# A change to a kernel

A Trainium2 kernel in Tile for eight cores. Each change is traced through the code before it is run; then its result is given, and at the end why.

## The inputs

From the reference program:

~~~python
kernel_name = 'mk_adaln_d1_jaxref_r4_cf851a'
_drawn_inputs = setup_float32
def setup_float32(seed: int=0):
    np.random.seed(seed)
    _w = jnp.asarray
    def _L0_attn_setup():
        import jax, jax.numpy as jnp
        import numpy as np
        B, SQ, H = (2, 512, 512)
        NH = 16
        HN = H // NH
        key = jax.random.key(0)
        ks = jax.random.split(key, 6)
        query = jax.random.normal(ks[0], (B, SQ, H), dtype=jnp.float32)
        k_in = jax.random.normal(ks[1], (B, SQ, H), dtype=jnp.float32)
        v_in = jax.random.normal(ks[2], (B, SQ, H), dtype=jnp.float32)
        Wqkv = jax.random.normal(ks[3], (3 * H, H), dtype=jnp.float32) * (1.0 / np.sqrt(H))
        Wproj = jax.random.normal(ks[4], (H, H), dtype=jnp.float32) * (1.0 / np.sqrt(H))
        bproj = jnp.zeros((H,), dtype=jnp.float32)
        return {'query': query, 'key': k_in, 'value': v_in, 'Wqkv': Wqkv, 'Wproj': Wproj, 'bproj': bproj}
    _L0_attn_in = _L0_attn_setup()
    def _L0_ffn_setup():
        import jax, jax.numpy as jnp
        import numpy as np
        B, S, D, H = (4, 512, 512, 2048)
        def fwht(x):
            orig_shape = x.shape
            n = orig_shape[-1]
            x = x.reshape(-1, n)
            h = 1
            while h < n:
                xb = x.reshape(-1, n // (2 * h), 2, h)
                a = xb[:, :, 0, :]
                b = xb[:, :, 1, :]
                x = jnp.stack([a + b, a - b], axis=2).reshape(-1, n)
                h *= 2
            scale = jnp.asarray(1.0 / np.sqrt(n), dtype=x.dtype)
            return (x * scale).reshape(orig_shape)
        key = jax.random.key(0)
        kx, k1, k2, k3 = jax.random.split(key, 4)
        x = jax.random.normal(kx, (B, S, D), dtype=jnp.float32)
        W1 = jax.random.normal(k1, (H, D), dtype=jnp.float32) * (1.0 / np.sqrt(D))
        W2 = jax.random.normal(k2, (D, H), dtype=jnp.float32) * (1.0 / np.sqrt(H))
        W3 = jax.random.normal(k3, (H, D), dtype=jnp.float32) * (1.0 / np.sqrt(D))
        return {'x': x, 'W1': W1, 'W2': W2, 'W3': W3}
    _L0_ffn_in = _L0_ffn_setup()
    _L0_c = _w((lambda *s: np.random.randn(*s).astype(np.float32) * 0.05)(2, 512))
    _L0_wmod = _w((lambda *s: np.random.randn(*s).astype(np.float32) * 0.05)(512, 6 * 512) * 512 ** (-0.5))
    _d = {'L0_attn_query': _L0_attn_in['query'], 'L0_attn_key': _L0_attn_in['key'], 'L0_attn_value': _L0_attn_in['value'], 'L0_attn_Wqkv': _L0_attn_in['Wqkv'], 'L0_attn_Wproj': _L0_attn_in['Wproj'], 'L0_attn_bproj': _L0_attn_in['bproj'], 'L0_ffn_W1': _L0_ffn_in['W1'], 'L0_ffn_W2': _L0_ffn_in['W2'], 'L0_ffn_W3': _L0_ffn_in['W3'], 'L0_c': _L0_c, 'L0_wmod': _L0_wmod}
    _x0 = _d['L0_attn_query']
    _d['L0_attn_query'] = jax.random.normal(jax.random.fold_in(jax.random.key(0), 1), (2, 2048, 512), dtype=_x0.dtype)
    del _x0
    return _d
def setup_float32(seed=0):
    import zlib
    import numpy as np
    out = dict(_drawn_inputs(seed))
    spreads = {'L0_attn_bproj': (0.0, 1.191)}
    factors = {'L0_attn_Wqkv': 3.951, 'L0_attn_Wproj': 3.93}
    for name, (base, spread) in spreads.items():
        noise = np.random.default_rng([zlib.crc32(name.encode()), seed]).standard_normal(out[name].shape)
        drawn = base * np.exp(spread * noise) if base else spread * noise
        out[name] = jnp.asarray(drawn.astype(out[name].dtype))
    for name, factor in factors.items():
        out[name] = (out[name] * factor).astype(out[name].dtype)
    return out
def setup_inputs():
    return {k: jnp.asarray(v).astype(jnp.bfloat16) for k, v in setup_float32(0).items()}
~~~

## The kernel

This version passes the check below.

~~~python
import numpy as np
import ml_dtypes
import concourse.bass as bass
import concourse.tile as tile
from concourse import mybir
BF = mybir.dt.bfloat16
F32 = mybir.dt.float32
AF = mybir.ActivationFunctionType
ALU = mybir.AluOpType
ET = mybir.EngineType
GROUPS = [list(range(8))]
NORM = 1.0 / float(np.sqrt(32.0))
SHIFT = 62.0
EPS = 1e-5
def input_shard_spec():
    eight = ("core_a", "core_b", "hbm")
    return {
        "L0_ffn_W1": (eight, None),
        "L0_ffn_W3": (eight, None),
        "L0_ffn_W2": (eight, None),
        "L0_attn_Wproj": (eight, None),
    }
def _hadamard(n):
    h = np.ones((1, 1), np.float32)
    while h.shape[0] < n:
        h = np.block([[h, h], [h, -h]])
    return h
def kernel(tc, ins, outs):
    nc = tc.nc
    out = outs[0]
    x = ins["L0_attn_query"]
    xf = x[:, :, :].rearrange("b t d -> (b t) d")
    wqkv = ins["L0_attn_Wqkv"]
    wmod = ins["L0_wmod"]
    cin = ins["L0_c"]
    ident_d = nc.inline_tensor(np.eye(128, dtype=np.float32).astype(ml_dtypes.bfloat16), "ident_const")
    had_d = nc.inline_tensor(_hadamard(128).astype(ml_dtypes.bfloat16), "had_const")
    pid = nc.partition_id()
    b_own = pid // 4
    half = (pid // 2) % 2
    par = pid % 2
    import contextlib
    with contextlib.ExitStack() as st:
        const = st.enter_context(tc.sbuf_pool(name="const", bufs=1))
        work = st.enter_context(tc.sbuf_pool(name="work", bufs=2))
        ppool = st.enter_context(tc.sbuf_pool(name="ppool", bufs=2))
        psum = st.enter_context(tc.psum_pool(name="psum", bufs=1))
        xb = [const.tile([128, 8, 512], BF, name=f"xb{i}", tag="og", bufs=2) for i in range(2)]
        wm = [const.tile([128, 4, 512], BF, name=f"wm{i}", tag="fw", bufs=2) for i in range(2)]
        wmr = const.tile([128, 4, 256], BF, name="wmr")
        call = const.tile([12, 128], BF, name="call")
        ident = const.tile([128, 128], BF, name="ident")
        had = const.tile([128, 128], BF, name="had")
        bp = const.tile([1, 512], BF, name="bp")
        xr = const.tile([128, 4, 512], BF, name="xr")
        def load_x(j):
            nc.scalar.dma_start(
                out=xb[j // 2][:, 4 * (j % 2) : 4 * (j % 2) + 4, :],
                in_=xf[bass.ds(b_own * 2048 + 512 * j, 512), :].rearrange("(n p) d -> p n d", p=128),
            )
        load_x(0)
        nc.sync.dma_start(out=call[0:4, :], in_=cin[bass.ds(b_own, 1), :].rearrange("b (k p) -> (b k) p", p=128))
        nc.sync.dma_start(out=call[4:12, :], in_=cin[:, :].rearrange("b (k p) -> (b k) p", p=128))
        for i in range(2):
            nc.scalar.dma_start(
                out=wm[i][:], in_=wmod[:, 512 * i : 512 * i + 512].rearrange("(k p) n -> p k n", p=128)
            )
        nc.gpsimd.dma_start(out=ident[:], in_=ident_d[:, :])
        nc.gpsimd.dma_start(out=had[:], in_=had_d[:, :])
        load_x(1)
        load_x(2)
        load_x(3)
        WT = const.tile([128, 4, 4, 96], BF, name="WT")
        base = (half * 8 + par) * 96
        for i in range(4):
            nc.sync.dma_start_transpose(out=WT[:, :, i, :], in_=wqkv[bass.ds(base + 192 * i, 96), :])
        mhalf = const.tile([128, 4], F32, name="mhalf")
        nc.vector.memset(mhalf[:], -0.5)
        Vaug = const.tile([128, 16, 4, 33], BF, name="Vaug")
        nc.vector.memset(Vaug[:, :, :, 32:33], 1.0)
        ones = const.tile([1, 128], BF, name="ones")
        nc.vector.memset(ones[:], 1.0)
        hT = const.tile([128, 16, 4, 128], BF, name="hT")
        mv = const.tile([128, 16, 2], F32, name="mv")
        KT = const.tile([128, 2048], BF, name="KT")
        QT = const.tile([128, 2048], BF, name="QT")
        def ln_chunk(j):
            xc = xb[j // 2][:, 4 * (j % 2) : 4 * (j % 2) + 4, :]
            xn = work.tile([128, 4, 512], BF, name="xn")
            stt = work.tile([128, 4, 6], F32, name="stt")
            for t in range(4):
                n = 4 * j + t
                nc.vector.bn_stats(stt[:, t, :], xc[:, t, :])
                nc.vector.bn_aggr(mv[:, n, :], stt[:, t, :])
            ve = work.tile([128, 4], F32, name="ve")
            rs = work.tile([128, 4], F32, name="rs")
            nc.vector.tensor_scalar(ve[:], mv[:, 4 * j : 4 * j + 4, 1], EPS, None, op0=ALU.add)
            nc.gpsimd.tensor_tensor(rs[:], ve[:], mhalf[:], ALU.pow)
            for t in range(4):
                n = 4 * j + t
                eng = nc.gpsimd if t % 2 else nc.vector
                eng.tensor_scalar(
                    xn[:, t, :], xc[:, t, :], mv[:, n, 0:1], rs[:, t : t + 1], op0=ALU.subtract, op1=ALU.mult
                )
            nc.sync.dma_start_transpose(
                out=hT[:, 4 * j : 4 * j + 4, :, :].rearrange("p t c k -> p (t c) k"),
                in_=xn[:].rearrange("p t d -> p (t d)"),
            )
        th = const.tile([12, 128], F32, name="th")
        nc.scalar.activation(out=th[:], in_=call[:], func=AF.Tanh, scale=0.5)
        sl = const.tile([12, 128], F32, name="sl")
        slb = const.tile([12, 128], BF, name="slb")
        nc.vector.scalar_tensor_tensor(sl[:], th[:], 1.0, call[:], op0=ALU.add, op1=ALU.mult)
        nc.vector.tensor_scalar(slb[:], sl[:], 0.5, None, op0=ALU.mult)
        ps_c = psum.tile([128, 12], BF, name="ps_c", tag="M", bufs=2)
        nc.tensor.transpose(ps_c[:], slb[:], ident[0:12, 0:12])
        sT = const.tile([128, 12], BF, name="sT")
        nc.vector.tensor_copy(sT[:], ps_c[:])
        ps_m = psum.tile([128, 8], F32, name="ps_m", tag="M", bufs=2)
        for m in range(8):
            for k in range(4):
                nc.tensor.matmul(
                    ps_m[:, m : m + 1], wm[m // 4][:, k, 128 * (m % 4) : 128 * (m % 4) + 128], sT[:, k : k + 1], start=(k == 0), stop=(k == 3)
                )
        sa_bf = const.tile([128, 4], BF, name="sa_bf")
        ca1 = const.tile([128, 4], F32, name="ca1")
        nc.vector.tensor_copy(sa_bf[:], ps_m[:, 0:4])
        nc.vector.tensor_scalar(ca1[:], ps_m[:, 4:8], 1.0, None, op0=ALU.add)
        WR = const.tile([128, 4, 3, 128], BF, name="WR")
        for t in range(3):
            nc.gpsimd.tensor_copy(
                WR[:, :, t, :].rearrange("p c (i d) -> p c i d", i=4), WT[:, :, :, 32 * t : 32 * t + 32]
            )
        WS = const.tile([128, 4, 3, 128], BF, name="WS")
        for ch in range(4):
            nc.vector.tensor_scalar(
                WS[:, ch, :, :].rearrange("p a b -> p (a b)"),
                WR[:, ch, :, :].rearrange("p a b -> p (a b)"),
                ca1[:, ch : ch + 1],
                None,
                op0=ALU.mult,
            )
        ps_b = psum.tile([128, 2], F32, name="ps_b", tag="M", bufs=2)
        for o, t in ((0, 0), (1, 2)):
            for ch in range(4):
                nc.tensor.matmul(
                    ps_b[:, o : o + 1], WR[:, ch, t, :], sa_bf[:, ch : ch + 1], start=(ch == 0), stop=(ch == 3)
                )
        qvb = const.tile([128, 2], F32, name="qvb")
        nc.vector.tensor_copy(qvb[:], ps_b[:])
        ln_chunk(0)
        W13s = const.tile([128, 2, 4, 256], BF, name="W13s")
        W2s = const.tile([128, 16, 64], BF, name="W2s")
        Wps = const.tile([128, 4, 64], BF, name="Wps")
        W13 = const.tile([128, 8, 2, 4, 256], BF, name="W13")
        W2g = const.tile([128, 8, 16, 64], BF, name="W2g")
        PM = const.tile([128, 8, 512], BF, name="PM")
        pms = const.tile([128, 512], BF, name="pms")
        ga = const.tile([128, 512], F32, name="ga")
        gb = const.tile([128, 512], F32, name="gb")
        cb1 = const.tile([128, 512], F32, name="cb1")
        sb = const.tile([128, 512], F32, name="sb")
        def broadcast(dst, src, pattern="R p f -> S p R f", stream=None):
            with tc.collective(replica_groups=GROUPS, shared_outs=[dst], sems=1, stream=stream) as cc:
                inc = cc.remote_dma_broadcast_einops(dst, src, remote_sem=cc.sems[0], repeat=pattern)
                cc.wait_inc(cc.sems[0], inc, acquire=[dst])
        def weights_load():
            nc.gpsimd.dma_start(
                out=wmr[:], in_=wmod[:, bass.ds(pid * 256 + 1024, 256)].rearrange("(k p) n -> p k n", p=128)
            )
            nc.gpsimd.dma_start(out=bp[:], in_=ins["L0_attn_bproj"][:].unsqueeze(0))
            for b in range(2):
                nc.gpsimd.dma_start(
                    out=xr[64 * b : 64 * b + 64, :, :],
                    in_=x[b, :, :].rearrange("(J S t) d -> S t J d", J=4, S=8)[bass.ds(pid, 1), :, :, :].rearrange(
                        "s t J d -> (s t) J d"
                    ),
                )
            nc.sync.dma_start_transpose(out=Wps[:], in_=ins["L0_attn_Wproj"][:, :])
            nc.sync.dma_start_transpose(out=W2s[:], in_=ins["L0_ffn_W2"][:, :])
            nc.sync.dma_start_transpose(out=W13s[:, 0], in_=ins["L0_ffn_W1"][:, :])
            nc.sync.dma_start_transpose(out=W13s[:, 1], in_=ins["L0_ffn_W3"][:, :])
        def weights_prep():
            srep = const.tile([128, 4, 2, 64], BF, name="srep")
            for k in range(4):
                nc.gpsimd.tensor_copy(srep[:, k, 0, :], sT[:, 4 + k : 5 + k].to_broadcast([128, 64]))
                nc.gpsimd.tensor_copy(srep[:, k, 1, :], sT[:, 8 + k : 9 + k].to_broadcast([128, 64]))
            ps_r = psum.tile([128, 256], F32, name="ps_r", tag="M", bufs=2)
            for k in range(4):
                nc.tensor.matmul(ps_r[:], srep[:, k, :, :], wmr[:, k, :], start=(k == 0), stop=(k == 3))
            nc.vector.tensor_copy(pms[:, 256:512], ps_r[:])
            nc.gpsimd.tensor_copy(pms[:, 0:256], Wps[:].rearrange("p a b -> p (a b)"))
            cur = W2s
            for s in range(4):
                h = 1 << s
                nxt = const.tile([128, 16, 64], BF if s == 3 else F32, name=f"fw{s}", tag="fw", bufs=2)
                cv = cur[:].rearrange("p (a two h) d -> p a two h d", two=2, h=h)
                nv = nxt[:].rearrange("p (a two h) d -> p a two h d", two=2, h=h)
                for a in range(8 // h):
                    nc.gpsimd.tensor_tensor(nv[:, a, 0], cv[:, a, 0], cv[:, a, 1], ALU.add)
                    nc.gpsimd.tensor_tensor(nv[:, a, 1], cv[:, a, 0], cv[:, a, 1], ALU.subtract)
                cur = nxt
            W2h = const.tile([128, 16, 64], BF, name="W2h")
            for hh in range(2):
                ps_h = psum.tile([128, 8, 64], F32, name="ps_h", tag="M", bufs=2)
                nc.tensor.matmul(ps_h[:], had[:], cur[:, 8 * hh : 8 * hh + 8, :], start=True, stop=True)
                nc.vector.tensor_copy(W2h[:, 8 * hh : 8 * hh + 8, :], ps_h[:])
            broadcast(PM[:], pms[:])
            broadcast(
                W13[:].rearrange("p r a b c -> p r (a b c)"), W13s[:].rearrange("p a b c -> p (a b c)")
            )
            broadcast(W2g[:].rearrange("p r a b -> p r (a b)"), W2h[:].rearrange("p a b -> p (a b)"))
            mods = PM[:, :, 256:512].rearrange("p (m h) f -> p m h f", h=2)
            def guard(dst, m):
                sg = work.tile([128, 512], F32, name="sg", tag="tA")
                d = dst[:].rearrange("p (h f) -> p h f", h=2)
                s_ = sg[:].rearrange("p (h f) -> p h f", h=2)
                nc.vector.tensor_scalar(s_, mods[:, m], 0.0, 0.5, op0=ALU.is_ge, op1=ALU.subtract)
                nc.vector.scalar_tensor_tensor(d, mods[:, m], -1.0, mods[:, m], op0=ALU.mult, op1=ALU.max)
                nc.vector.scalar_tensor_tensor(d, d, 0.25, s_, op0=ALU.max, op1=ALU.mult)
            guard(ga, 0)
            guard(gb, 3)
            nc.gpsimd.tensor_copy(sb[:].rearrange("p (h f) -> p h f", h=2), mods[:, 1])
            nc.gpsimd.tensor_scalar(
                cb1[:].rearrange("p (h f) -> p h f", h=2), mods[:, 2], 1.0, None, op0=ALU.add
            )
        def qkv_chunk(j):
            S = psum.tile([128, 3, 512], F32, name="S3", tag="S3")
            for o, t in ((0, 1), (2, 0)):
                for ch in range(4):
                    nc.tensor.matmul(
                        S[:, o, :],
                        WS[:, ch, t, :],
                        hT[:, 4 * j : 4 * j + 4, ch, :],
                        start=(ch == 0),
                        stop=(ch == 3),
                    )
            for t in range(4):
                for ch in range(4):
                    nc.tensor.matmul(
                        S[:, 1, 128 * t : 128 * t + 128],
                        hT[:, 4 * j + t, ch, :],
                        WS[:, ch, 2, :],
                        start=(ch == 0),
                        stop=(ch == 3),
                    )
            ts = slice(512 * j, 512 * j + 512)
            nc.vector.tensor_copy(KT[:, ts], S[:, 0, :])
            nc.vector.tensor_scalar(QT[:, ts], S[:, 2, :], qvb[:, 0:1], None, op0=ALU.add)
            nc.vector.tensor_copy(
                Vaug[:, 4 * j : 4 * j + 4, :, 0:32], S[:, 1, :].rearrange("p (t h d) -> p t h d", t=4, h=4)
            )
        units = [(qc, ktp, h) for qc in range(8) for ktp in range(8) for h in range(4)]
        groups = []
        i = 0
        while i < len(units):
            n = 3 if len(groups) % 2 == 0 else 2
            groups.append(units[i : i + n])
            i += n
        rstat = const.tile([128, 2, 8], F32, name="rstat")
        nc.vector.memset(rstat[:], 1.0)
        send = [const.tile([128, 8, 64], BF, name=f"send{J}") for J in range(4)]
        recv = [const.tile([128, 8, 64], BF, name=f"recv{J}") for J in range(4)]
        P_tiles = {}
        pv = {}
        def emit_qk(g):
            us = groups[g]
            S = psum.tile([128, len(us), 512], F32, name=f"S{3 - g % 2}", tag=f"S{3 - g % 2}")
            for kk in range(2):
                for u, (qc, ktp, h) in enumerate(us):
                    kt = 2 * ktp + kk
                    nc.tensor.matmul(
                        S[:, u, 256 * kk : 256 * kk + 256],
                        KT[32 * h : 32 * h + 32, 128 * kt : 128 * kt + 128],
                        QT[32 * h : 32 * h + 32, 256 * qc : 256 * qc + 256],
                        start=True,
                        stop=True,
                    )
            P = ppool.tile([128, len(us), 512], BF, name=f"P{3 - g % 2}")
            nc.scalar.activation(out=P[:], in_=S[:], func=AF.Exp, scale=NORM, bias=-SHIFT)
            P_tiles[g] = P
        def emit_pv(g):
            P = P_tiles.pop(g)
            done = None
            for u, (qc, ktp, h) in enumerate(groups[g]):
                if ktp == 0 and h == 0:
                    if done is not None:
                        finish_pv(done)
                    pv[qc] = psum.tile([128, 2, 4, 33], F32, name="PV", tag="PV")
                for kk in range(2):
                    for qb in range(2):
                        kt = 2 * ktp + kk
                        nc.tensor.matmul(
                            pv[qc][:, qb, h, :],
                            P[:, u, 256 * kk + 128 * qb : 256 * kk + 128 * qb + 128],
                            Vaug[:, kt, h, :],
                            start=(kt == 0 and h == 0 and qb == 0),
                            stop=(kt == 15 and h == 3 and qb == 1),
                            skip_group_check=True,
                        )
                if ktp == 7 and h == 3:
                    done = qc
            return done
        norm_ctx = {}
        def finish_pv(qc):
            p = pv.pop(qc)
            rl = work.tile([128, 8], F32, name="rl")
            nc.vector.reciprocal(rl[:], p[:, :, :, 32].rearrange("p a b -> p (a b)"))
            ctx = work.tile([128, 2, 4, 32], BF, name="ctx")
            nc.vector.tensor_tensor(
                ctx[:].rearrange("p a b d -> p (a b) d"),
                p[:, :, :, 0:32].rearrange("p a b d -> p (a b) d"),
                rl[:].unsqueeze(2).to_broadcast([128, 8, 32]),
                ALU.mult,
            )
            nc.vector.tensor_tensor(rstat[:, 0, :], rstat[:, 0, :], rl[:], ALU.max)
            nc.vector.tensor_tensor(rstat[:, 1, :], rstat[:, 1, :], rl[:], ALU.min)
            norm_ctx[qc] = ctx
        def finish_qc(qc):
            if qc in pv:
                finish_pv(qc)
            ctx = norm_ctx.pop(qc)
            pt = psum.tile([128, 256], BF, name="pt", tag="M", bufs=2)
            for qb in range(2):
                nc.tensor.transpose(
                    pt[:, 128 * qb : 128 * qb + 128], ctx[:, qb].rearrange("p h d -> p (h d)"), ident[:]
                )
            J = qc // 2
            nc.vector.tensor_scalar(
                send[J][:, 4 * (qc % 2) : 4 * (qc % 2) + 4, :].rearrange("p s t -> p (s t)"),
                pt[:],
                qvb[:, 1:2],
                None,
                op0=ALU.add,
            )
            if qc % 2 == 1:
                with tc.collective(replica_groups=GROUPS, shared_outs=[recv[J][:]], sems=1) as cc:
                    inc = cc.remote_dma_broadcast_einops(
                        recv[J][:], send[J][:], remote_sem=cc.sems[0], rearrange="R p S f -> S p R f"
                    )
                    cc.wait_inc(cc.sems[0], inc, acquire=[recv[J][:]])
        def ffn(J):
            m0 = psum.tile([128, 512], F32, name="m0", tag="M", bufs=2)
            for ch in range(4):
                nc.tensor.matmul(
                    m0[:],
                    recv[J][:, 2 * ch : 2 * ch + 2, :],
                    PM[:, :, 64 * ch : 64 * ch + 64],
                    start=(ch == 0),
                    stop=False,
                )
            nc.tensor.matmul(m0[:], ones[:], bp[:], start=False, stop=True)
            t0 = work.tile([128, 512], F32, name="t0", tag="tA")
            x2 = work.tile([128, 512], F32, name="x2")
            nc.vector.tensor_tensor(t0[:], m0[:], ga[:], ALU.mult)
            nc.vector.scalar_tensor_tensor(x2[:], t0[:], 2.0, xr[:, J, :], op0=ALU.mult, op1=ALU.add)
            s6 = work.tile([128, 6], F32, name="s6")
            m2 = work.tile([128, 2], F32, name="m2")
            nc.vector.bn_stats(s6[:], x2[:])
            nc.vector.bn_aggr(m2[:], s6[:])
            v2 = work.tile([128, 1], F32, name="v2")
            r2 = work.tile([128, 1], F32, name="r2")
            nc.vector.tensor_scalar(v2[:], m2[:, 1:2], EPS, None, op0=ALU.add)
            nc.gpsimd.tensor_tensor(r2[:], v2[:], mhalf[:, 0:1], ALU.pow)
            t1 = work.tile([128, 512], F32, name="t1", tag="tA")
            h2 = work.tile([128, 512], BF, name="h2")
            nc.vector.scalar_tensor_tensor(t1[:], x2[:], m2[:, 0:1], cb1[:], op0=ALU.subtract, op1=ALU.mult)
            nc.vector.scalar_tensor_tensor(h2[:], t1[:], r2[:], sb[:], op0=ALU.mult, op1=ALU.add)
            yield 3
            mt = psum.tile([128, 4, 128], BF, name="mt", tag="M", bufs=2)
            for ch in range(4):
                nc.tensor.transpose(mt[:, ch, :], h2[:, 128 * ch : 128 * ch + 128], ident[:])
            h2T = work.tile([128, 4, 128], BF, name="h2T")
            nc.vector.tensor_copy(h2T[:], mt[:])
            yield 1
            hid = work.tile([128, 16, 128], BF, name="hid", bufs=1)
            for R in range(8):
                mg = psum.tile([128, 2, 2, 128], F32, name="mg", tag="M", bufs=2)
                for w in range(2):
                    for q in range(2):
                        for ch in range(4):
                            nc.tensor.matmul(
                                mg[:, w, q, :],
                                W13[:, R, w, ch, 128 * q : 128 * q + 128],
                                h2T[:, ch, :],
                                start=(ch == 0),
                                stop=(ch == 3),
                            )
                tt = work.tile([128, 2, 128], F32, name="tt")
                uu = work.tile([128, 2, 128], F32, name="uu")
                nc.scalar.activation(out=tt[:], in_=mg[:, 0], func=AF.Tanh, scale=0.5)
                nc.vector.scalar_tensor_tensor(uu[:], tt[:], 1.0, mg[:, 0], op0=ALU.add, op1=ALU.mult)
                nc.vector.tensor_tensor(hid[:, 2 * R : 2 * R + 2, :], uu[:], mg[:, 1], ALU.mult)
                yield 1
            mo = psum.tile([128, 512], F32, name="mo", tag="M", bufs=2)
            for o in range(16):
                nc.tensor.matmul(mo[:], hid[:, o, :], W2g[:, :, o, :], start=(o == 0), stop=(o == 15))
                if o % 4 == 3 and o < 15:
                    yield 1
            t2 = work.tile([128, 512], F32, name="t2", tag="tA")
            ob = work.tile([128, 512], BF, name="ob")
            nc.vector.tensor_tensor(t2[:], mo[:], gb[:], ALU.mult)
            nc.vector.scalar_tensor_tensor(
                ob[:], t2[:], 1.0 / float(np.sqrt(2048.0)), x2[:], op0=ALU.mult, op1=ALU.add
            )
            g_ = const.tile([128, 8, 512], BF, name="og", tag="og", bufs=2)
            broadcast(g_[:], ob[:], stream="out")
            for b in range(2):
                nc.sync.dma_start(
                    out=out[b, :, :].rearrange("(J R t) d -> J t R d", J=4, R=8)[J],
                    in_=g_[64 * b : 64 * b + 64, :, :],
                )
            yield 1
        with tc.manual_schedule(engines={ET.PE, ET.Activation}):
            weights_load_done = False
            chunks = 0
            fillers = []
            def fill(n):
                while n > 0 and fillers:
                    try:
                        n -= next(fillers[0])
                    except StopIteration:
                        fillers.pop(0)
            LAG = 2
            for g in range(len(groups) + LAG):
                if g < len(groups):
                    need = max(max(2 * u[1] + 1 for u in groups[g]) // 4, max(u[0] for u in groups[g]) // 2)
                    while chunks <= need:
                        if chunks > 0:
                            ln_chunk(chunks)
                        qkv_chunk(chunks)
                        chunks += 1
                        if chunks == 4:
                            weights_load()
                    emit_qk(g)
                if g >= LAG:
                    qc = emit_pv(g - LAG)
                    if qc is not None:
                        finish_qc(qc)
                        if qc == 0:
                            weights_prep()
                        if qc % 2 == 1:
                            fillers.append(ffn(qc // 2))
                            continue
                    fill(1)
            fill(1000)
~~~

## The check

Each version is built for the chip and then run in the instruction-level simulator with its race detector on. The run must end, and the outputs must be finite and agree with the reference within bounds. A version can fail by a data race, a semaphore race, a deadlock, NaN or inf, wrong values, a read of memory that it has not written, or a refusal by the build. The simulator fills memory that was never written with NaN and refuses most reads of bytes that still belong to an earlier tile. Tile gives a tile its slot at its first write; tiles of one tag take their slots in the order in which the code first writes them, while other ready work may be reordered; a deadlock over slots is found when the kernel is built.

## Change 1, to the kernel above

~~~diff
--- before.py
+++ after.py
@@ -45,6 +45,12 @@
         work = st.enter_context(tc.sbuf_pool(name="work", bufs=2))
         ppool = st.enter_context(tc.sbuf_pool(name="ppool", bufs=2))
         psum = st.enter_context(tc.psum_pool(name="psum", bufs=1))
+        mflip = [0]
+        def mtile(shape, dtype, name, tag=None):
+            if tag is None:
+                tag = ("MA", "MB")[mflip[0]]
+                mflip[0] ^= 1
+            return psum.tile(shape, dtype, name=name, tag=tag)
         xb = [const.tile([128, 8, 512], BF, name=f"xb{i}", tag="og", bufs=2) for i in range(2)]
         wm = [const.tile([128, 4, 512], BF, name=f"wm{i}", tag="fw", bufs=2) for i in range(2)]
         wmr = const.tile([128, 4, 256], BF, name="wmr")
@@ -53,102 +59,114 @@
         had = const.tile([128, 128], BF, name="had")
         bp = const.tile([1, 512], BF, name="bp")
         xr = const.tile([128, 4, 512], BF, name="xr")
-        def load_x(j):
-            nc.scalar.dma_start(
-                out=xb[j // 2][:, 4 * (j % 2) : 4 * (j % 2) + 4, :],
-                in_=xf[bass.ds(b_own * 2048 + 512 * j, 512), :].rearrange("(n p) d -> p n d", p=128),
-            )
-        load_x(0)
-        nc.sync.dma_start(out=call[0:4, :], in_=cin[bass.ds(b_own, 1), :].rearrange("b (k p) -> (b k) p", p=128))
-        nc.sync.dma_start(out=call[4:12, :], in_=cin[:, :].rearrange("b (k p) -> (b k) p", p=128))
+        def load_x(eng, n0, n):
+            eng.dma_start(
+                out=xb[n0 // 8][:, n0 % 8 : n0 % 8 + n, :],
+                in_=xf[bass.ds(b_own * 2048 + 128 * n0, 128 * n), :].rearrange("(n p) d -> p n d", p=128),
+            )
+        load_x(nc.sync, 0, 2)
+        load_x(nc.scalar, 2, 2)
+        nc.gpsimd.dma_start(out=call[0:4, :], in_=cin[bass.ds(b_own, 1), :].rearrange("b (k p) -> (b k) p", p=128))
+        nc.gpsimd.dma_start(out=call[4:12, :], in_=cin[:, :].rearrange("b (k p) -> (b k) p", p=128))
+        nc.gpsimd.dma_start(out=ident[:], in_=ident_d[:, :])
         for i in range(2):
             nc.scalar.dma_start(
                 out=wm[i][:], in_=wmod[:, 512 * i : 512 * i + 512].rearrange("(k p) n -> p k n", p=128)
             )
-        nc.gpsimd.dma_start(out=ident[:], in_=ident_d[:, :])
-        nc.gpsimd.dma_start(out=had[:], in_=had_d[:, :])
-        load_x(1)
-        load_x(2)
-        load_x(3)
         WT = const.tile([128, 4, 4, 96], BF, name="WT")
         base = (half * 8 + par) * 96
         for i in range(4):
             nc.sync.dma_start_transpose(out=WT[:, :, i, :], in_=wqkv[bass.ds(base + 192 * i, 96), :])
+        load_x(nc.gpsimd, 4, 4)
+        load_x(nc.gpsimd, 8, 4)
+        load_x(nc.gpsimd, 12, 4)
+        nc.gpsimd.dma_start(out=had[:], in_=had_d[:, :])
         mhalf = const.tile([128, 4], F32, name="mhalf")
         nc.vector.memset(mhalf[:], -0.5)
         Vaug = const.tile([128, 16, 4, 33], BF, name="Vaug")
         nc.vector.memset(Vaug[:, :, :, 32:33], 1.0)
         ones = const.tile([1, 128], BF, name="ones")
         nc.vector.memset(ones[:], 1.0)
-        hT = const.tile([128, 16, 4, 128], BF, name="hT")
+        warm = const.tile([128, 512], BF, name="warm")
+        nc.vector.memset(warm[:], 0.0)
+        hT = const.tile([128, 4, 2048], BF, name="hT")
         mv = const.tile([128, 16, 2], F32, name="mv")
         KT = const.tile([128, 2048], BF, name="KT")
         QT = const.tile([128, 2048], BF, name="QT")
+        WR = const.tile([128, 4, 3, 128], BF, name="WR")
+        sT = const.tile([128, 12], BF, name="sT")
+        msc = const.tile([128, 8], F32, name="msc")
+        def pe_warm(n):
+            wt = psum.tile([128, 512], F32, name="wt", tag="PV")
+            for _ in range(n):
+                nc.tensor.matmul(wt[:], warm[:, 0:128], warm[:], start=True, stop=True)
+        xns = {}
         def ln_chunk(j):
             xc = xb[j // 2][:, 4 * (j % 2) : 4 * (j % 2) + 4, :]
             xn = work.tile([128, 4, 512], BF, name="xn")
             stt = work.tile([128, 4, 6], F32, name="stt")
-            for t in range(4):
-                n = 4 * j + t
-                nc.vector.bn_stats(stt[:, t, :], xc[:, t, :])
-                nc.vector.bn_aggr(mv[:, n, :], stt[:, t, :])
             ve = work.tile([128, 4], F32, name="ve")
             rs = work.tile([128, 4], F32, name="rs")
+            for t in range(4):
+                nc.vector.bn_stats(stt[:, t, :], xc[:, t, :])
+                nc.vector.bn_aggr(mv[:, 4 * j + t, :], stt[:, t, :])
             nc.vector.tensor_scalar(ve[:], mv[:, 4 * j : 4 * j + 4, 1], EPS, None, op0=ALU.add)
             nc.gpsimd.tensor_tensor(rs[:], ve[:], mhalf[:], ALU.pow)
             for t in range(4):
                 n = 4 * j + t
-                eng = nc.gpsimd if t % 2 else nc.vector
-                eng.tensor_scalar(
+                nc.vector.tensor_scalar(
                     xn[:, t, :], xc[:, t, :], mv[:, n, 0:1], rs[:, t : t + 1], op0=ALU.subtract, op1=ALU.mult
                 )
-            nc.sync.dma_start_transpose(
-                out=hT[:, 4 * j : 4 * j + 4, :, :].rearrange("p t c k -> p (t c) k"),
-                in_=xn[:].rearrange("p t d -> p (t d)"),
-            )
-        th = const.tile([12, 128], F32, name="th")
-        nc.scalar.activation(out=th[:], in_=call[:], func=AF.Tanh, scale=0.5)
-        sl = const.tile([12, 128], F32, name="sl")
-        slb = const.tile([12, 128], BF, name="slb")
-        nc.vector.scalar_tensor_tensor(sl[:], th[:], 1.0, call[:], op0=ALU.add, op1=ALU.mult)
-        nc.vector.tensor_scalar(slb[:], sl[:], 0.5, None, op0=ALU.mult)
-        ps_c = psum.tile([128, 12], BF, name="ps_c", tag="M", bufs=2)
-        nc.tensor.transpose(ps_c[:], slb[:], ident[0:12, 0:12])
-        sT = const.tile([128, 12], BF, name="sT")
-        nc.vector.tensor_copy(sT[:], ps_c[:])
-        ps_m = psum.tile([128, 8], F32, name="ps_m", tag="M", bufs=2)
-        for m in range(8):
-            for k in range(4):
-                nc.tensor.matmul(
-                    ps_m[:, m : m + 1], wm[m // 4][:, k, 128 * (m % 4) : 128 * (m % 4) + 128], sT[:, k : k + 1], start=(k == 0), stop=(k == 3)
-                )
-        sa_bf = const.tile([128, 4], BF, name="sa_bf")
-        ca1 = const.tile([128, 4], F32, name="ca1")
-        nc.vector.tensor_copy(sa_bf[:], ps_m[:, 0:4])
-        nc.vector.tensor_scalar(ca1[:], ps_m[:, 4:8], 1.0, None, op0=ALU.add)
-        WR = const.tile([128, 4, 3, 128], BF, name="WR")
-        for t in range(3):
-            nc.gpsimd.tensor_copy(
-                WR[:, :, t, :].rearrange("p c (i d) -> p c i d", i=4), WT[:, :, :, 32 * t : 32 * t + 32]
-            )
-        WS = const.tile([128, 4, 3, 128], BF, name="WS")
-        for ch in range(4):
-            nc.vector.tensor_scalar(
-                WS[:, ch, :, :].rearrange("p a b -> p (a b)"),
-                WR[:, ch, :, :].rearrange("p a b -> p (a b)"),
-                ca1[:, ch : ch + 1],
-                None,
-                op0=ALU.mult,
-            )
-        ps_b = psum.tile([128, 2], F32, name="ps_b", tag="M", bufs=2)
-        for o, t in ((0, 0), (1, 2)):
-            for ch in range(4):
-                nc.tensor.matmul(
-                    ps_b[:, o : o + 1], WR[:, ch, t, :], sa_bf[:, ch : ch + 1], start=(ch == 0), stop=(ch == 3)
-                )
-        qvb = const.tile([128, 2], F32, name="qvb")
-        nc.vector.tensor_copy(qvb[:], ps_b[:])
-        ln_chunk(0)
+            xns[j] = xn
+        def h_chunk(j, tags, engs):
+            xn = xns.pop(j)
+            for c2 in range(2):
+                T = mtile([128, 2, 512], BF, "T", tag=tags[c2])
+                for c in range(2):
+                    ch = 2 * c2 + c
+                    for t in range(4):
+                        nc.tensor.transpose(
+                            T[:, c, 128 * t : 128 * t + 128], xn[:, t, 128 * ch : 128 * ch + 128], ident[:]
+                        )
+                    o = hT[:, ch, 512 * j : 512 * j + 512]
+                    if engs[ch] == "a":
+                        nc.scalar.activation(
+                            out=o, in_=T[:, c, :], func=AF.Identity, scale=msc[:, 4 + ch : 5 + ch], bias=msc[:, ch : ch + 1]
+                        )
+                    else:
+                        nc.vector.tensor_scalar(
+                            o, T[:, c, :], msc[:, 4 + ch : 5 + ch], msc[:, ch : ch + 1], op0=ALU.mult, op1=ALU.add
+                        )
+        def mod_own():
+            th = const.tile([12, 128], F32, name="th")
+            nc.scalar.activation(out=th[:], in_=call[:], func=AF.Tanh, scale=0.5)
+            sl = const.tile([12, 128], F32, name="sl")
+            slb = const.tile([12, 128], BF, name="slb")
+            nc.vector.scalar_tensor_tensor(sl[:], th[:], 1.0, call[:], op0=ALU.add, op1=ALU.mult)
+            nc.vector.tensor_scalar(slb[:], sl[:], 0.5, None, op0=ALU.mult)
+            ps_c = mtile([128, 12], BF, "ps_c", tag="MA")
+            nc.tensor.transpose(ps_c[:], slb[:], ident[0:12, 0:12])
+            nc.vector.tensor_copy(sT[:], ps_c[:])
+            ps_m = mtile([128, 8], F32, "ps_m", tag="MB")
+            for m in range(8):
+                for k in range(4):
+                    nc.tensor.matmul(
+                        ps_m[:, m : m + 1],
+                        wm[m // 4][:, k, 128 * (m % 4) : 128 * (m % 4) + 128],
+                        sT[:, k : k + 1],
+                        start=(k == 0),
+                        stop=(k == 3),
+                    )
+            nc.vector.tensor_copy(msc[:, 0:4], ps_m[:, 0:4])
+            nc.vector.tensor_scalar(msc[:, 4:8], ps_m[:, 4:8], 1.0, None, op0=ALU.add)
+        def reorder_w():
+            for t, eng in ((1, nc.scalar), (0, nc.gpsimd), (2, nc.scalar)):
+                o = WR[:, :, t, :].rearrange("p c (i d) -> p c i d", i=4)
+                i = WT[:, :, :, 32 * t : 32 * t + 32]
+                if eng is nc.scalar:
+                    eng.copy(o, i)
+                else:
+                    eng.tensor_copy(o, i)
         W13s = const.tile([128, 2, 4, 256], BF, name="W13s")
         W2s = const.tile([128, 16, 64], BF, name="W2s")
         Wps = const.tile([128, 4, 64], BF, name="Wps")
@@ -180,12 +198,13 @@
             nc.sync.dma_start_transpose(out=W2s[:], in_=ins["L0_ffn_W2"][:, :])
             nc.sync.dma_start_transpose(out=W13s[:, 0], in_=ins["L0_ffn_W1"][:, :])
             nc.sync.dma_start_transpose(out=W13s[:, 1], in_=ins["L0_ffn_W3"][:, :])
+        W2h = const.tile([128, 16, 64], BF, name="W2h")
         def weights_prep():
             srep = const.tile([128, 4, 2, 64], BF, name="srep")
             for k in range(4):
                 nc.gpsimd.tensor_copy(srep[:, k, 0, :], sT[:, 4 + k : 5 + k].to_broadcast([128, 64]))
                 nc.gpsimd.tensor_copy(srep[:, k, 1, :], sT[:, 8 + k : 9 + k].to_broadcast([128, 64]))
-            ps_r = psum.tile([128, 256], F32, name="ps_r", tag="M", bufs=2)
+            ps_r = mtile([128, 256], F32, "ps_r", tag="MA")
             for k in range(4):
                 nc.tensor.matmul(ps_r[:], srep[:, k, :, :], wmr[:, k, :], start=(k == 0), stop=(k == 3))
             nc.vector.tensor_copy(pms[:, 256:512], ps_r[:])
@@ -196,13 +215,11 @@
                 nxt = const.tile([128, 16, 64], BF if s == 3 else F32, name=f"fw{s}", tag="fw", bufs=2)
                 cv = cur[:].rearrange("p (a two h) d -> p a two h d", two=2, h=h)
                 nv = nxt[:].rearrange("p (a two h) d -> p a two h d", two=2, h=h)
-                for a in range(8 // h):
-                    nc.gpsimd.tensor_tensor(nv[:, a, 0], cv[:, a, 0], cv[:, a, 1], ALU.add)
-                    nc.gpsimd.tensor_tensor(nv[:, a, 1], cv[:, a, 0], cv[:, a, 1], ALU.subtract)
+                nc.gpsimd.tensor_tensor(nv[:, :, 0], cv[:, :, 0], cv[:, :, 1], ALU.add)
+                nc.gpsimd.tensor_tensor(nv[:, :, 1], cv[:, :, 0], cv[:, :, 1], ALU.subtract)
                 cur = nxt
-            W2h = const.tile([128, 16, 64], BF, name="W2h")
             for hh in range(2):
-                ps_h = psum.tile([128, 8, 64], F32, name="ps_h", tag="M", bufs=2)
+                ps_h = mtile([128, 8, 64], F32, "ps_h", tag="MA")
                 nc.tensor.matmul(ps_h[:], had[:], cur[:, 8 * hh : 8 * hh + 8, :], start=True, stop=True)
                 nc.vector.tensor_copy(W2h[:, 8 * hh : 8 * hh + 8, :], ps_h[:])
             broadcast(PM[:], pms[:])
@@ -224,33 +241,41 @@
             nc.gpsimd.tensor_scalar(
                 cb1[:].rearrange("p (h f) -> p h f", h=2), mods[:, 2], 1.0, None, op0=ALU.add
             )
-        def qkv_chunk(j):
-            S = psum.tile([128, 3, 512], F32, name="S3", tag="S3")
-            for o, t in ((0, 1), (2, 0)):
+        def proj_t(t, j, dst):
+            for ch in range(4):
+                nc.tensor.matmul(
+                    dst, WR[:, ch, t, :], hT[:, ch, 512 * j : 512 * j + 512], start=(ch == 0), stop=(ch == 3)
+                )
+        def k_chunk(j, dst, eng=None):
+            proj_t(1, j, dst)
+            if eng == "a":
+                nc.scalar.copy(KT[:, 512 * j : 512 * j + 512], dst)
+            else:
+                nc.vector.tensor_copy(KT[:, 512 * j : 512 * j + 512], dst)
+        def q_chunk(j, dst, eng=None):
+            proj_t(0, j, dst)
+            nc.vector.tensor_copy(QT[:, 512 * j : 512 * j + 512], dst)
+        def v_chunk(j, dst, eng=None):
+            for t in range(4):
+                n = 4 * j + t
                 for ch in range(4):
                     nc.tensor.matmul(
-                        S[:, o, :],
-                        WS[:, ch, t, :],
-                        hT[:, 4 * j : 4 * j + 4, ch, :],
+                        dst[:, 128 * t : 128 * t + 128],
+                        hT[:, ch, 128 * n : 128 * n + 128],
+                        WR[:, ch, 2, :],
                         start=(ch == 0),
                         stop=(ch == 3),
                     )
-            for t in range(4):
-                for ch in range(4):
-                    nc.tensor.matmul(
-                        S[:, 1, 128 * t : 128 * t + 128],
-                        hT[:, 4 * j + t, ch, :],
-                        WS[:, ch, 2, :],
-                        start=(ch == 0),
-                        stop=(ch == 3),
-                    )
-            ts = slice(512 * j, 512 * j + 512)
-            nc.vector.tensor_copy(KT[:, ts], S[:, 0, :])
-            nc.vector.tensor_scalar(QT[:, ts], S[:, 2, :], qvb[:, 0:1], None, op0=ALU.add)
-            nc.vector.tensor_copy(
-                Vaug[:, 4 * j : 4 * j + 4, :, 0:32], S[:, 1, :].rearrange("p (t h d) -> p t h d", t=4, h=4)
-            )
-        units = [(qc, ktp, h) for qc in range(8) for ktp in range(8) for h in range(4)]
+            o = Vaug[:, 4 * j : 4 * j + 4, :, 0:32]
+            i = dst.rearrange("p (t h d) -> p t h d", t=4, h=4)
+            if eng == "a":
+                nc.scalar.copy(o, i)
+            else:
+                nc.vector.tensor_copy(o, i)
+        units = [
+            (qc, ktp, h) for j in range(4) for qc in range(2) for ktp in (2 * j, 2 * j + 1) for h in range(4)
+        ]
+        units += [(qc, ktp, h) for qc in range(2, 8) for ktp in range(8) for h in range(4)]
         groups = []
         i = 0
         while i < len(units):
@@ -281,12 +306,10 @@
             P_tiles[g] = P
         def emit_pv(g):
             P = P_tiles.pop(g)
-            done = None
+            done = []
             for u, (qc, ktp, h) in enumerate(groups[g]):
                 if ktp == 0 and h == 0:
-                    if done is not None:
-                        finish_pv(done)
-                    pv[qc] = psum.tile([128, 2, 4, 33], F32, name="PV", tag="PV")
+                    pv[qc] = psum.tile([128, 2, 4, 33], F32, name="PV", tag="MB" if qc == 1 else "PV")
                 for kk in range(2):
                     for qb in range(2):
                         kt = 2 * ktp + kk
@@ -299,7 +322,8 @@
                             skip_group_check=True,
                         )
                 if ktp == 7 and h == 3:
-                    done = qc
+                    finish_pv(qc)
+                    done.append(qc)
             return done
         norm_ctx = {}
         def finish_pv(qc):
@@ -317,21 +341,15 @@
             nc.vector.tensor_tensor(rstat[:, 1, :], rstat[:, 1, :], rl[:], ALU.min)
             norm_ctx[qc] = ctx
         def finish_qc(qc):
-            if qc in pv:
-                finish_pv(qc)
             ctx = norm_ctx.pop(qc)
-            pt = psum.tile([128, 256], BF, name="pt", tag="M", bufs=2)
+            pt = mtile([128, 256], BF, "pt")
             for qb in range(2):
                 nc.tensor.transpose(
                     pt[:, 128 * qb : 128 * qb + 128], ctx[:, qb].rearrange("p h d -> p (h d)"), ident[:]
                 )
             J = qc // 2
-            nc.vector.tensor_scalar(
-                send[J][:, 4 * (qc % 2) : 4 * (qc % 2) + 4, :].rearrange("p s t -> p (s t)"),
-                pt[:],
-                qvb[:, 1:2],
-                None,
-                op0=ALU.add,
+            nc.vector.tensor_copy(
+                send[J][:, 4 * (qc % 2) : 4 * (qc % 2) + 4, :].rearrange("p s t -> p (s t)"), pt[:]
             )
             if qc % 2 == 1:
                 with tc.collective(replica_groups=GROUPS, shared_outs=[recv[J][:]], sems=1) as cc:
@@ -340,7 +358,7 @@
                     )
                     cc.wait_inc(cc.sems[0], inc, acquire=[recv[J][:]])
         def ffn(J):
-            m0 = psum.tile([128, 512], F32, name="m0", tag="M", bufs=2)
+            m0 = mtile([128, 512], F32, "m0")
             for ch in range(4):
                 nc.tensor.matmul(
                     m0[:],
@@ -366,37 +384,40 @@
             h2 = work.tile([128, 512], BF, name="h2")
             nc.vector.scalar_tensor_tensor(t1[:], x2[:], m2[:, 0:1], cb1[:], op0=ALU.subtract, op1=ALU.mult)
             nc.vector.scalar_tensor_tensor(h2[:], t1[:], r2[:], sb[:], op0=ALU.mult, op1=ALU.add)
-            yield 3
-            mt = psum.tile([128, 4, 128], BF, name="mt", tag="M", bufs=2)
+            yield ("wait", 5)
+            mt = mtile([128, 4, 128], BF, "mt")
             for ch in range(4):
                 nc.tensor.transpose(mt[:, ch, :], h2[:, 128 * ch : 128 * ch + 128], ident[:])
             h2T = work.tile([128, 4, 128], BF, name="h2T")
             nc.vector.tensor_copy(h2T[:], mt[:])
-            yield 1
+            yield ("wait", 1)
             hid = work.tile([128, 16, 128], BF, name="hid", bufs=1)
-            for R in range(8):
-                mg = psum.tile([128, 2, 2, 128], F32, name="mg", tag="M", bufs=2)
-                for w in range(2):
-                    for q in range(2):
+            for i in range(4):
+                mg = mtile([128, 4, 128], F32, "mg")
+                mu = mtile([128, 4, 128], F32, "mu")
+                for w, dst in ((0, mg), (1, mu)):
+                    for q in range(4):
                         for ch in range(4):
                             nc.tensor.matmul(
-                                mg[:, w, q, :],
-                                W13[:, R, w, ch, 128 * q : 128 * q + 128],
+                                dst[:, q, :],
+                                W13[:, 2 * i + q // 2, w, ch, 128 * (q % 2) : 128 * (q % 2) + 128],
                                 h2T[:, ch, :],
                                 start=(ch == 0),
                                 stop=(ch == 3),
                             )
-                tt = work.tile([128, 2, 128], F32, name="tt")
-                uu = work.tile([128, 2, 128], F32, name="uu")
-                nc.scalar.activation(out=tt[:], in_=mg[:, 0], func=AF.Tanh, scale=0.5)
-                nc.vector.scalar_tensor_tensor(uu[:], tt[:], 1.0, mg[:, 0], op0=ALU.add, op1=ALU.mult)
-                nc.vector.tensor_tensor(hid[:, 2 * R : 2 * R + 2, :], uu[:], mg[:, 1], ALU.mult)
-                yield 1
-            mo = psum.tile([128, 512], F32, name="mo", tag="M", bufs=2)
+                        yield ("pe", 230)
+                    if w == 0:
+                        tt = work.tile([128, 4, 128], F32, name="tt", bufs=1)
+                        uu = work.tile([128, 4, 128], F32, name="uu", bufs=1)
+                        nc.scalar.activation(out=tt[:], in_=mg[:], func=AF.Tanh, scale=0.5)
+                        nc.vector.scalar_tensor_tensor(uu[:], tt[:], 1.0, mg[:], op0=ALU.add, op1=ALU.mult)
+                nc.vector.tensor_tensor(hid[:, 4 * i : 4 * i + 4, :], uu[:], mu[:], ALU.mult)
+            yield ("wait", 1)
+            mo = mtile([128, 512], F32, "mo")
             for o in range(16):
                 nc.tensor.matmul(mo[:], hid[:, o, :], W2g[:, :, o, :], start=(o == 0), stop=(o == 15))
-                if o % 4 == 3 and o < 15:
-                    yield 1
+                if o < 15:
+                    yield ("pe", 220)
             t2 = work.tile([128, 512], F32, name="t2", tag="tA")
             ob = work.tile([128, 512], BF, name="ob")
             nc.vector.tensor_tensor(t2[:], mo[:], gb[:], ALU.mult)
@@ -410,37 +431,72 @@
                     out=out[b, :, :].rearrange("(J R t) d -> J t R d", J=4, R=8)[J],
                     in_=g_[64 * b : 64 * b + 64, :, :],
                 )
-            yield 1
+            yield ("pe", 0)
         with tc.manual_schedule(engines={ET.PE, ET.Activation}):
-            weights_load_done = False
-            chunks = 0
             fillers = []
-            def fill(n):
-                while n > 0 and fillers:
+            events = []
+            credit = [0.0]
+            blocked = [0]
+            def fill(slot, budget):
+                credit[0] = min(credit[0] + budget, budget)
+                while fillers and credit[0] > 0 and slot >= blocked[0]:
                     try:
-                        n -= next(fillers[0])
+                        kind, v = next(fillers[0])
                     except StopIteration:
                         fillers.pop(0)
+                        continue
+                    if kind == "wait":
+                        blocked[0] = slot + v
+                    else:
+                        credit[0] -= v
+            def q_filler(j):
+                q_chunk(j, mtile([128, 512], F32, "mq")[:])
+                yield ("pe", 900)
+            def start_ffn(J):
+                fillers.append(ffn(J))
+            ln_chunk(0)
+            pe_warm(12)
+            mod_own()
+            reorder_w()
+            h_chunk(0, ("MA", "MB"), "avav")
+            ln_chunk(1)
+            S = psum.tile([128, 2, 512], F32, name="S2", tag="S2")
+            k_chunk(0, S[:, 0, :], "a")
+            q_chunk(0, S[:, 1, :])
+            v_chunk(0, psum.tile([128, 3, 512], F32, name="S3", tag="S3")[:, 0, :], "a")
+            weights_load()
+            chunks = 1
             LAG = 2
             for g in range(len(groups) + LAG):
                 if g < len(groups):
-                    need = max(max(2 * u[1] + 1 for u in groups[g]) // 4, max(u[0] for u in groups[g]) // 2)
+                    need = max(2 * u[1] + 1 for u in groups[g]) // 4
                     while chunks <= need:
-                        if chunks > 0:
-                            ln_chunk(chunks)
-                        qkv_chunk(chunks)
+                        j = chunks
+                        if j > 1:
+                            ln_chunk(j)
+                        h_chunk(j, ("MA", "MA"), "vvvv")
+                        k_chunk(j, mtile([128, 512], F32, "mk", tag="MA")[:])
+                        v_chunk(j, mtile([128, 512], F32, "mvv", tag="MA")[:])
                         chunks += 1
                         if chunks == 4:
-                            weights_load()
+                            weights_prep()
                     emit_qk(g)
                 if g >= LAG:
-                    qc = emit_pv(g - LAG)
-                    if qc is not None:
-                        finish_qc(qc)
+                    for qc in emit_pv(g - LAG):
+                        events.append((g + 2, finish_qc, qc))
+                        if qc % 2 == 1:
+                            events.append((g + 5, start_ffn, qc // 2))
+                            if qc < 7:
+                                fillers.append(q_filler(qc // 2 + 1)) if qc > 1 else None
                         if qc == 0:
-                            weights_prep()
-                        if qc % 2 == 1:
-                            fillers.append(ffn(qc // 2))
-                            continue
-                    fill(1)
-            fill(1000)
+                            fillers.append(q_filler(1))
+                for e in [e for e in events if e[0] <= g]:
+                    events.remove(e)
+                    e[1](e[2])
+                fill(g, 560)
+            for e in events:
+                e[1](e[2])
+            blocked[0] = 0
+            while fillers:
+                blocked[0] = 0
+                fill(1, 1e9)
~~~

### Trace

1. The diff, hunk by hunk.
 - `mtile` replaces tag "M" (bufs=2) by tags "MA" and "MB", one slot each since psum has bufs=1. An untagged call takes MA, then MB, alternately, starting from `mflip = [0]`.
 - Loads move between the sync, scalar and gpsimd queues; `load_x` takes a start block and a count. `warm` is added, and `hT` becomes [128, 4, 2048].
 - `ln_chunk` stores `xn` in `xns`. `h_chunk` transposes it on PE into `T` and applies scale and bias from `msc`. `WS`, `ca1`, `sa_bf` and `qvb` go away; projections read `WR`.
 - `weights_prep`: PSUM tags become MA, `W2h` moves out, and the butterfly loops become two instructions per stage.
 - `qkv_chunk` splits into `k_chunk`, `q_chunk` and `v_chunk`. `units` interleaves qc 0 and 1 over four key chunks.
 - `emit_pv`: the tile of qc 1 takes tag "MB"; `done` is a list.
 - `finish_qc` and `ffn` use `mtile`; `mg` and `mu` are separate tiles.
 - The main loop gains `events`, `credit`, `blocked` and `q_filler`.

2. PSUM space. S3 takes 3 banks, S2 takes 2, PV 1, MA 1 and MB 1, for 8 banks. `T` at [128, 2, 512] BF is 2048 bytes, one bank. `PV` at 2*4*33*4 = 1056 bytes fits one, and `mg` at 4*128*4 = 2048 fits. The space closes at exactly 8.

3. Loads. `load_x(nc.sync, 0, 2)` and `load_x(nc.scalar, 2, 2)` fill blocks 0-3; the three gpsimd calls fill 4-7, 8-11 and 12-15. For n0=8 the index is `xb[1][:, 0:4]`, for 12 `xb[1][:, 4:8]`. All 16 blocks are written. `call` rows 0-11, `ident`, `wm` and `had` are still loaded.

4. Prologue. Are `msc`, `sT` and `WR` written before use? `mod_own()` writes `sT` and `msc[:, 0:8]`, `reorder_w()` writes WR for t=1, 0 and 2, and both precede `h_chunk(0, ...)`. `pe_warm(12)` reads `warm`, which is memset, and uses PV, which has no later reader and is released.
 The shift that `qvb` supplied is now in h itself, through `bias=msc[:, ch : ch + 1]`, so Q and V carry it. K carries it too, which adds to each query's scores a term constant over keys and leaves softmax unchanged. Numerically this closes, and the removed adds of `qvb` have their replacement.

5. Engine legality. GpSimd touches no PSUM: `WR`, `WT`, `W2s` and `fw` are in SBUF. The merged butterfly `nv[:, :, 0]` has dims partition, a, h, d, that is three free dims. The transposes write BF from BF input. ACT and DVE read `T` from PSUM and write SBUF. Nothing illegal is visible.

6. Group arithmetic. Even groups hold 3 units and odd groups 2, so group 2k begins at unit 5k. Units 0-63 are four blocks of 16: 8 units of qc 0, then 8 of qc 1. Hence:
 - first unit of qc 1: unit 8, in group 3 (units 8-9);
 - last unit of qc 0: unit 55, in group 22 (units 55-57);
 - last unit of qc 1: unit 63, in group 25 (units 63-64);
 - qc 2 begins at unit 64, group 25.

7. Lifetime of the MB slot. `emit_pv(3)`, at g=5, makes `pv[1]` with `tag="MB" if qc == 1 else "PV"` and first writes it there. Its last matmuls come in `emit_pv(25)`, called at g=27, followed by the reads in `finish_pv(1)`. Tag MB has one slot, so from g=5 to g=27 no other MB tile can be placed.

8. Does anything ask for MB in that interval? The chunk work for j=1, 2 and 3 uses `("MA", "MA")` and `tag="MA"`. `weights_prep`, run at chunks == 4, uses MA for `ps_r` and `ps_h`. These close. The untagged calls remain: `mq`, `pt`, and those in `ffn`.

9. First untagged calls. At g=24, `emit_pv(22)` ends qc 0, returns [0], and runs `events.append((g + 2, finish_qc, qc))`, giving (26, finish_qc, 0), and `fillers.append(q_filler(1))`. Then `fill(24, 560)`: credit is 560 and `blocked` 0, so the filler runs. `mtile([128, 512], F32, "mq")` is the first untagged call and gets MA; the flip becomes 1. It yields 900, leaving credit -340. At g=25 credit is 220 and the filler ends without another tile.
 At g=26, `emit_pv(24)` emits units 60-62, then the event is due. `finish_qc(0)` runs `pt = mtile([128, 256], BF, "pt")`, the second untagged call, which gets MB.

10. Can `pt` get that slot? Its first write is `nc.tensor.transpose(pt[...], ...)`, emitted at g=26. MB still belongs to `pv[1]`, whose unit 63 matmuls are emitted at g=27 and whose reads follow. Both are PE work inside `with tc.manual_schedule(engines={ET.PE, ET.Activation})`, which puts PE in code order. The transpose therefore waits for the release of `pv[1]`; the release waits for unit 63; unit 63 stands behind the transpose on PE. That is a cycle, independent of data and of timing.
 Could PE pass the transpose? The queue's reordering is of LDWEIGHTS only: the Trainium skill's TensorE page says the matmuls themselves stay in program order. With these tags and this order of code, only a `manual_schedule` that did not hold the code order would avoid the cycle. The printed lines give it no other evident purpose on PE.

11. Q chunks, continuing. Chunk 1 serves qc 2 and 3: `q_filler(1)` is emitted at g=24 and `emit_qk(25)` at g=25 reads `QT[:, 512:768]`. That closes. Chunk 2 serves qc 4 and 5: it is appended when qc 3 ends. Unit 127 is in group 50 (units 125-127), so the append happens at g=52. But qc 4 starts at unit 128, in group 51 (units 128-129), whose `emit_qk(51)` runs at g=51 and reads `QT[:, 1024:1280]`. Its only writer, `q_filler(2)`, is emitted at g=52 at the earliest. This is a second fault, a read of never-written SBUF, but it shows only when the program executes.

12. Chunk 3, for comparison: qc 5 ends at unit 191, group 76 (190-192), and unit 192 of qc 6 lies in that same group. `emit_qk(76)` at g=76 precedes the append at g=78, so it has the same fault.

13. Other places. The `ffn` order `mg`, `mu`, then `mo` alternates two slots, and each tile's readers are emitted before the next tile of its tag except where other fillers or `pt` come between. `hid`, `tt` and `uu` with bufs=1 are ordered by their readers. `finish_pv` runs inside `emit_pv` before the next `PV` tile, so tag PV closes.

14. Weighing. Two faults stand. The slot cycle of steps 7-10 is certain under code order on PE and is found while the kernel is built. The unwritten `QT` columns of steps 11-12 need execution and so come later. The forecast is a deadlock reported over tag MB: `pt` of qc 0 waiting on `PV` of qc 1. If PE were free to reorder, the unwritten read would be the failure instead.

Verdict before the run: it deadlocks (chance of passing: 2 in 100).

### Result

The version deadlocked.

~~~text
concourse.bass_interp.DeadlockException: Deadlock detected!
Tile pt_1047 (needed by I-1048, InstMatmult from kernel.py::347) is waiting for a slot of tag 'MB' of pool 'psum' (bufs=1); all of that tag's slots are held by PV_414.
If the tiles on a line above must be live at the same time, raise bufs= for their tag or give some of them another tag.
Core 0, ins I-1049, InstMatmult from kernel.py::347 deadlocked waiting for instruction I-1048, InstMatmult from kernel.py::347 to start in instruction I-1049
Core 0, ins I-1050, InstTensorCopy from kernel.py::351 deadlocked waiting for instruction I-1048, InstMatmult from kernel.py::347 to complete in instruction I-1050
Core 0, ins I-1050, InstTensorCopy from kernel.py::351 deadlocked waiting for instruction I-1049, InstMatmult from kernel.py::347 to complete in instruction I-1050
Core 0, ins I-1052, InstMatmult from kernel.py::297 deadlocked waiting for instruction I-1049, InstMatmult from kernel.py::347 to start in instruction I-1052
Core 0, ins I-1053, InstMatmult from kernel.py::297 deadlocked waiting for instruction I-1052, InstMatmult from kernel.py::297 to start in instruction I-1053
Core 0, ins I-1054, InstMatmult from kernel.py::297 deadlocked waiting for instruction I-1053, InstMatmult from kernel.py::297 to start in instruction I-1054
Core 0, ins I-1055, InstMatmult from kernel.py::297 deadlocked waiting for instruction I-1053, InstMatmult from /opt
~~~

## Trying a fix

Steps 7 to 10 found it: pt_1047 of qc 0, first written by I-1048 at kernel.py::347, waits for MB, held by PV_414 of qc 1. With one slot per tag and PE in code order, short tiles must avoid an open tile's tag. Mended alike: mq, pt during ffn, and steps 11 and 12.

~~~diff
--- before.py
+++ after.py
@@ -343,5 +343,5 @@
         def finish_qc(qc):
             ctx = norm_ctx.pop(qc)
-            pt = mtile([128, 256], BF, "pt")
+            pt = mtile([128, 256], BF, "pt", tag=("MA", "MB")[mflip[0]])
             for qb in range(2):
                 nc.tensor.transpose(
@@ -395,6 +395,6 @@
             for i in range(4):
                 mg = mtile([128, 4, 128], F32, "mg")
-                mu = mtile([128, 4, 128], F32, "mu")
-                for w, dst in ((0, mg), (1, mu)):
+                for w in range(2):
+                    dst = mg if w == 0 else mtile([128, 4, 128], F32, "mu")
                     for q in range(4):
                         for ch in range(4):
@@ -412,5 +412,5 @@
                         nc.scalar.activation(out=tt[:], in_=mg[:], func=AF.Tanh, scale=0.5)
                         nc.vector.scalar_tensor_tensor(uu[:], tt[:], 1.0, mg[:], op0=ALU.add, op1=ALU.mult)
-                nc.vector.tensor_tensor(hid[:, 4 * i : 4 * i + 4, :], uu[:], mu[:], ALU.mult)
+                nc.vector.tensor_tensor(hid[:, 4 * i : 4 * i + 4, :], uu[:], dst[:], ALU.mult)
             yield ("wait", 1)
             mo = mtile([128, 512], F32, "mo")
@@ -451,5 +451,5 @@
                         credit[0] -= v
             def q_filler(j):
-                q_chunk(j, mtile([128, 512], F32, "mq")[:])
+                q_chunk(j, mtile([128, 512], F32, "mq", tag=("MA", "MB")[mflip[0]])[:])
                 yield ("pe", 900)
             def start_ffn(J):
@@ -487,8 +487,6 @@
                         if qc % 2 == 1:
                             events.append((g + 5, start_ffn, qc // 2))
-                            if qc < 7:
-                                fillers.append(q_filler(qc // 2 + 1)) if qc > 1 else None
-                        if qc == 0:
-                            fillers.append(q_filler(1))
+                        elif qc < 6:
+                            fillers.insert(0, q_filler(qc // 2 + 1))
                 for e in [e for e in events if e[0] <= g]:
                     events.remove(e)
~~~

`pt` and `mq` now take the tag opposite the last tile of `ffn` without flipping, MA before `ffn` starts, so neither meets `PV` of qc 1 nor a half-filled `mg`, `mu` or `mo`. Chunks 2 and 3 of Q are queued in front at g=40 and g=65, ahead of their reads at 51 and 76. PSUM stays at 8 banks. What remains is the rewritten prologue and the collectives, which have not yet executed. Chance of passing: 80 in 100.

The patched version passed the check.

The pass confirms that no slot cycle and no read of unwritten `QT` is left; it was not run on a chip. It tests the patches to `pt`, `mq`, `mu` and the Q chunks together, none alone. The patch cures the fault and keeps the change. Only `pt` and `mq` give up the alternation: they do not flip it, so successive ones can share a tag, while the tiles of `ffn` still alternate. `q_filler(1)` is still queued at g=24, one group before its read.

## Why change 1 failed

The rule, from the code and the message: with one slot per tag, a tile must not be first written, in a fixed order, ahead of the current holder's last use. Before the change the accumulator of every qc had tag PV, and the short tiles had tag "M" with `bufs=2`. A tile left open across a yield, `mo`, still left them a second slot, and `mg` was read before its yield.

On a chip. The build stops while the instructions are being ordered, so no program exists and nothing reaches a chip.

The trace in hindsight. The forecast was right, by the right cause; steps 7 to 10 decided it. Step 13 is incomplete: it sets aside the case "where other fillers or `pt` come between" and does not follow it. Step 14's "Two faults stand" is at least one short: by the printed budgets `pt` of qc 2 is emitted at g=42 and gets MB, while `mg` of `i` = 1 holds MB with two of its four `q` blocks still to be written. That fault was never run alone; the patched version takes the opposite tag there and first asks for `mu` after the readers of `mg`. The fault of steps 11 and 12 was not run either; the patched version inserts those Q fillers at the front, when qc 2 and qc 4 end. Step 10's reading of code order on PE agrees with the message.

To carry over. When alternating tags with one PSUM slot each also carry a long-lived accumulator, or a tile left open across a yield, under a fixed order, list every other tile first written between that tile's first write and its last use, and find the tag each one receives; for an untagged call, follow the alternation to that point.
